# A change to a kernel

A Trainium2 kernel in raw Bass. Each change is traced through the code before it is run; then its result is given, and at the end why.

## The inputs

From the reference program:

~~~python
kernel_name = 'mk_flamingo_gated_d2_seqx_r8_ba23d6'
~~~

The reference program's inputs, by name, type and shape:

~~~text
x: float32 [2, 512, 128]
ctx_768: float32 [2, 77, 96]
g_xattn: float32 [2]
g_ffn: float32 [2]
L0_xattn_wq: float32 [128, 128]
L0_xattn_bq: float32 [128]
L0_xattn_wk: float32 [96, 128]
L0_xattn_bk: float32 [128]
L0_xattn_wv: float32 [96, 128]
L0_xattn_bv: float32 [128]
L0_xattn_wo: float32 [128, 128]
L0_xattn_bo: float32 [128]
L0_ffn_ew: float32 [6, 3]
L0_ffn_act_w: float32 [6]
L0_ffn_We: float32 [20, 128, 128]
L0_ffn_be: float32 [20, 128]
L0_ffn_Wq: float32 [6, 128, 128]
L0_ffn_Wk: float32 [6, 128, 128]
L0_ffn_Wv: float32 [6, 128, 128]
L0_ffn_Wo: float32 [6, 128, 128]
L0_ffn_ln_g: float32 [128]
L0_ffn_ln_b: float32 [128]
L1_xattn_Wq: float32 [128, 128]
L1_xattn_bq: float32 [128]
L1_xattn_Wk: float32 [96, 128]
L1_xattn_bk: float32 [128]
L1_xattn_Wv: float32 [96, 128]
L1_xattn_bv: float32 [128]
L1_xattn_Wo: float32 [128, 128]
L1_xattn_bo: float32 [128]
L1_ffn_w_router: float32 [128, 64]
L1_ffn_b_router: float32 [64]
L1_ffn_we_gate: float32 [64, 128, 64]
L1_ffn_we_up: float32 [64, 128, 64]
L1_ffn_we_down: float32 [64, 64, 128]
L1_ffn_ws_gate: float32 [128, 64]
L1_ffn_ws_up: float32 [128, 64]
L1_ffn_ws_down: float32 [64, 128]
~~~

## The kernel

This version passes the check below. Parts that the changes do not touch are left out, as marked.

~~~python
import concourse.bass as bass
from concourse import mybir
from contextlib import ExitStack
def flamingo_gated_two_layer(
    nc,
    x, ctx_t, g_all,
    x_wq, x_wkv, x_wo, x_bqk, x_bvo,
    f_wpost, f_wk, f_wv, f_ew, f_be, f_actw, ln_gb,
    w_router, b_router, moe_gate, moe_up, moe_down, sh_gate_up, sh_down,
    c_ident, c_ident_bf, c_sel_x, c_sel_f, c_sel_e, c_ident_h,
    out,
):
    f32, bf16, f16 = mybir.dt.float32, mybir.dt.bfloat16, mybir.dt.float16
    u32 = mybir.dt.uint32
    ALU = mybir.AluOpType
    ACT = mybir.ActivationFunctionType
    AX = mybir.AxisListType
    D = 128
    NT = x.shape[1]
    CH = 4
    QW = NT * 128 // CH
    B = 2
    SQ = NT * 128 // B
    SK = ctx_t.shape[2]
    DC = ctx_t.shape[1]
    NN = 6
    G = 4
    ROWS_M = 96
    KR = ROWS_M + 3 * G
    NP = 32
    NE = 64
    FE = 64
    SHIFT = 2048.0
    QPART = (0, 0, 0, 1, 1, 2)
    KPART = (0, 1, 2, 0, 1, 0)
    HEADS = {'X': 16, 'F': 8}
    DH = {'X': 8, 'F': 16}
    KT = {'X': 1, 'F': 4}
    KW = {'X': SK, 'F': 128}
    PR = 4
    def x_slots(L, extras, follow):
        n = 4 * CH
        slots = dict(extras)
        def put(q, *steps):
            slots[q] = list(slots.get(q, [])) + list(steps)
        for s in range(2 * CH):
            put(2 * s + 3, ('otT', 'X', L, s))
            if s % 2:
                put(2 * s + 4, ('ctxT', 'X', L, s // 2))
                put(2 * s + 5, ('wox', L, s // 2))
                for k, steps in enumerate(follow(s // 2)):
                    put(2 * s + 5 + k, *steps)
        st = []
        for q in range(-4, max(slots) + 1):
            if 0 <= q < n:
                st.append(('st', 'X', L, q // 2, q % 2, 0))
            if q + 4 < n:
                at = ('X', L, (q + 4) // 2, q % 2)
                st += [('s',) + at + (t,) for t in (0, 1)] + [('mp',) + at]
            if 0 <= q + 3 < n:
                at = ('X', L, (q + 3) // 2, (q + 3) % 2)
                st += [('mT',) + at, ('md',) + at]
            if 0 <= q - 1 < n:
                st.append(('pv', 'X', L, (q - 1) // 2, (q - 1) % 2, 0))
                if q % 2 == 0:
                    st.append(('otc', 'X', L, (q - 1) // 2))
            st += slots.get(q, [])
        return st
    def x_keys(L, b):
        return [[('xk', L, b), ('ks', 'X', L, b)], [('xv', L, b)], [('kw', 'X', L, b)], [('kr', 'X', L, b)]]
    def x_query(L, i):
        return [[('ls', 'X', L, i)], [('ln', 'X', L, i)], [('xT', 'X', L, i)], [('xq', L, i), ('qs', 'X', L, i)], [('qw', 'X', L, i)], [('qr', 'X', L, i)]]
    def f_query(i):
        b = i // 2
        go = [[('ls', 'F', 0, i)], [('ln', 'F', 0, i)], [('xT', 'F', 0, i)], [('we', 0, i)], [('wq', 0, i), ('qs', 'F', 0, i)], [], [], [], []]
        if i < CH - 1:
            go[5] += [('qw', 'F', 0, i)]
            go[6] += [('qr', 'F', 0, i)]
        if i % 2:
            go[5] += [('ka', 0, b)]
            go[6] += [('kb', 0, b), ('ks', 'F', 0, b)]
            go[7] += [('kw', 'F', 0, b)]
            go[8] += [('kr', 'F', 0, b)]
        if i == 1:
            go[7] += [('va', 0, 0)]
            go[8] += [('vb', 0, 0)]
        return go
    def m_rows(i):
        return [[('ls', 'M', 0, i)], [('ln', 'M', 0, i)], [('xT', 'M', 0, i)]]
    def f_tiles(s, g):
        return [('s', 'F', 0, s, g, j) for j in range(8)]
    def f_slot(s, extras={}):
        c, i = divmod(s, CH)
        last = CH * NN - 1
        st = []
# ... lines 96 to 99 left out
        at = {4: (0, 1, 5, 7), 2: (0, 7), 0: ()}[len(jobs)]
# ... lines 101 to 154 left out
                st.append(('otc', 'F', 0, s - 1))
        return st
    flat = lambda groups: [st for group in groups for st in group]
    before = [('init',)] + [('ls', 'X', 0, i) for i in range(CH)] + flat(x_keys(0, 0))
    for i in range(CH):
        before += [('ln', 'X', 0, i), ('xT', 'X', 0, i)]
    for i in range(CH):
        before += [('xq', 0, i), ('qs', 'X', 0, i), ('qw', 'X', 0, i)] + ([('qr', 'X', 0, i - 1)] if i else [])
    before += [('qr', 'X', 0, CH - 1)] + flat(x_keys(0, 1))
    more = {k + 2: group for k, group in enumerate(x_keys(1, 0) + x_keys(1, 1))}
    more[10] = [('we_first',)]
    more[20] = f_tiles(0, 0) + [('mp', 'F', 0, 0, 0)]
    more[21] = f_tiles(0, 1) + [('mT', 'F', 0, 0, 0), ('md', 'F', 0, 0, 0), ('mp', 'F', 0, 0, 1)]
    late = {}
    for k, group in enumerate(f_query(CH - 1)):
        late[0, max(k - 3, 0)] = late.get((0, max(k - 3, 0)), []) + group
    late[0, 6] = [('wl_k', 1)]
    before += x_slots(0, more, lambda i: f_query(i) if i < CH - 1 else []) + f_slot(0, late)
    turns = [sum((f_slot(CH * c + i) for i in (1, 2, 3, 4)), []) for c in range(NN - 1)]
    tail = {}
    for i in range(CH):
        go = [[('fin', i)], [('fl', i)]] + x_query(1, i)
        for k, group in enumerate(go):
            s_, p_ = divmod(8 * (CH * (NN - 1) + 1 + i) + 5 + k, 8)
            tail.setdefault((s_, p_), []).extend(group)
    after = sum((f_slot(CH * (NN - 1) + i, tail) for i in (1, 2, 3)), [])
    n = CH * NN
    after += [('pv', 'F', 0, n - 1, 1, 3), ('otc', 'F', 0, n - 1)]
    early = {-4: tail.get((n, 0), []), -3: [('otT', 'F', 0, n - 1)] + tail.get((n, 1), []), -2: [('ctxT', 'F', 0, n - 1)] + tail.get((n, 2), []),
             -1: [('wo', NN - 1, CH - 1)] + tail.get((n, 3), []) + tail.get((n, 4), [])}
    for k in range(5, 16):
        early[k - 5] = tail.get((n + k // 8, k % 8), [])
    after += x_slots(1, early, m_rows) + [('moe',)]
    everything = before + sum(turns, []) + after
    MISC = ('xk', 'xv', 'xT', 'xq', 'mT', 'otT', 'ctxT', 'wox', 'wo', 'we', 'wq', 'va', 'vb', 'ka', 'kb', 'fin')
    def keys_sem(way, st):
        return f'k_{way}{st[-1]}' if st[1] == 'F' else f'kx_{way}{st[-2]}{st[-1]}'
    RING = 3
    bank_of, bank_before, held = {}, {}, {}
    for part in [before] + turns + [after]:
        for n, st in enumerate(st for st in part if st[0] == 's' or st[0] in MISC):
# ... lines 196 to 198 left out
    def written(st):
        return f'bank_written{bank_of[st]}'
    def read(st):
        return f'bank_read{bank_of[st]}'
    group_at = {st[1:]: n for n, st in enumerate(st for st in everything if st[0] == 'mp')}
    def rows_sem(st):
        return f'm_in{group_at[st[1:5]] % 8}' if st[0] in ('md', 'st') else None
# ... lines 206 to 219 left out
    level, total, ordinal = {}, {}, {}
    for st in everything:
        ordinal[st] = total.setdefault(st[0], 0)
        total[st[0]] += 1
        for name, by in signals(st):
            total[name] = total.get(name, 0) + by
            level[name, st] = total[name]
    per_turn = {}
    for st in turns[0]:
        for name, by in signals(st):
            per_turn[name] = per_turn.get(name, 0) + by
    def count(name, st, turn):
        return level[name, st] if turn is None else turn * per_turn[name] + (level[name, st] - per_turn[name])
    def dyn(v, turn):
        return v if turn is None else turn + (v - 1)
    kv_split_of = {}
    with ExitStack() as ctx:
        def sb(name, shape, dt=f32):
            return ctx.enter_context(nc.sbuf_tensor(name, shape, dt))
        def pb(name, shape):
            return ctx.enter_context(nc.psum_tensor(name, shape, f32))
        def sem(name):
            return ctx.enter_context(nc.semaphore(name))
        X = sb("x_tok", [128, NT, D])
        NODE = sb("node_t", [128, NN + 1, NT * 128])
        QA = [sb(f"qa{i}", [128, 16, QW], bf16) for i in range(CH)]
        KAF = [sb(f"kaf{b}", [128, 8, SQ], bf16) for b in (0, 1)]
        KAX = [[sb(f"kax{L}{b}", [128, 16, SK], bf16) for b in (0, 1)] for L in (0, 1)]
        VFB = sb("vf", [128, 2, 4, 8, 32])
        VF = [VFB[:, b, :, :, :] for b in (0, 1)]
        SELE = VFB[:, :, :, :, :].rearrange("p b k h d -> p (b k h d)").bitcast(f16).rearrange("p (e n) -> p e n", n=128)
        VX = [[sb(f"vx{L}{b}", [128, 16, 32]) for b in (0, 1)] for L in (0, 1)]
        PT = [sb(f"pt{n}", [128, G, QW]) for n in range(PR)]
        NM = [sb(f"nm{n}", [128, 2, G]) for n in range(4)]
        MR = [sb(f"mr{n}", [128, 2, G]) for n in range(4)]
        MP = [sb(f"mp{n}", [128, 2, 3, G], bf16) for n in range(4)]
        MT = [sb(f"mt{n}", [3 * G, QW], bf16) for n in range(4)]
        OTS = [sb(f"ots{n}", [128, 2, QW]) for n in range(2)]
        REC = [sb(f"rec{n}", [128, 2, 8]) for n in range(2)]
        CTX = [sb(f"ctx{n}", [128, 2, D]) for n in range(2)]
        CTXT = [sb(f"ctxt{n}", [128, QW]) for n in range(2)]
        QT = [sb(f"qt{i}", [128, QW]) for i in range(CH)]
        QX = [sb(f"qx{n}", [128, QW]) for n in range(2)]
        QP = [sb(f"qp{n}", [128, 3, QW], bf16) for n in range(2)]
        QR = sb("qr", [128, QW])
        KIN = sb("kin", [128, SQ])
        KX = sb("kx", [128, SQ])
        KP = sb("kp", [128, 3, SQ], bf16)
        ZERO = sb("zero", [128, 2], bf16)
        KRS = sb("krs", [128, SQ])
        BNS = [sb(f"bns{n}", [128, 2, 6]) for n in range(CH)]
        MV = [sb(f"mv{n}", [128, 2, 2]) for n in range(CH)]
        VE = [sb(f"ve{n}", [128, 2]) for n in range(CH)]
        RSTD = [sb(f"rstd{n}", [128, 2]) for n in range(CH)]
        FT = [sb(f"ft{n}", [128, 2, D]) for n in range(2)]
        XN = [sb(f"xn{n}", [128, 2, D]) for n in range(2)]
        NEGHALF = sb("neghalf", [128, 2])
        CT = sb("ctx_in", [DC, B, SK])
        XW = sb("xw", [128, 2, 4, D])
        XB = sb("xb", [128, 2, 2])
        XBV = sb("xbv", [128, 2, 2, D])
        WPOST = sb("wpost", [128, 3, D])
        WK = sb("wk", [128, 2, D])
        WV = sb("wv", [128, 2, D])
        EW = sb("ew", [128, 3 * NN])
        BE = sb("be", [128, 3 * NN])
        EWBE = sb("ewbe", [128, 3 * NN])
        ACTW = sb("actw", [128, NN])
        GALL = sb("gall", [128, 4])
        TG = sb("tg", [128, 4])
        LNGB = sb("lngb", [128, 2, D])
        IDENT = sb("ident", [128, 128])
        IDB = sb("identb", [128, 128], bf16)
        IDH = sb("identh", [128, 128], f16)
        WR = sb("wr", [128, NE])
        BR = sb("br", [128, NE])
        WG = sb("wg", [128, NE * FE])
        WU = sb("wu", [128, NE * FE])
        WS = sb("ws", [128, 2 * FE])
        WD = NODE[:, 1:5, :].rearrange("p a t -> p (a t)")
        WSD = NODE[0:FE, 5, 0:D]
        MSC = [NODE[:, 6, 0:512], NODE[:, 6, 512:1024]]
        def qa_f32(i, lo, n):
            return QA[i][:, :, :].rearrange("p h t -> p (h t)").bitcast(f32)[:, lo:lo + n]
        ST = [pb(f"st{n}", [128, G, QW]) for n in range(2)]
        OT = pb("ot", [128, 2, QW])
        BANK = [pb(f"bank{n}", [128, 512]) for n in range(RING)]
        names = ['load_x', 'load_c', 'load_w', 'load_f', 'load_m', 'load_d', 'zeroed', 'ready', 'dve_step', 'act_step', 'pool_step',
                 'tg_ready', 'gu_done', 'silu_done', 'ht_done', 'wb_done', 'y_done', 'yt_copied', 'y_tok', 'y_added', 'out_done',
                 'log_done', 'sig_done', 'w_ready', 'wT_done', 'wT_copied'] + [n for n in total if n not in {s[0] for s in everything}]
        sems = {n: sem(n) for n in dict.fromkeys(names)}
        qd = [nc.dram_tensor(f"q_parts{i}", (3, 128, QW), bf16, kind="Internal").ap() for i in range(CH)]
        kd = [nc.dram_tensor(f"k_parts{b}", (3, 128, SQ), bf16, kind="Internal").ap() for b in (0, 1)]
        kdx = [[nc.dram_tensor(f"kx_parts{L}{b}", (3, 128, SK), bf16, kind="Internal").ap() for b in (0, 1)] for L in (0, 1)]
        block = ctx.enter_context(nc.Block())
        def prior(kind, st, back=1):
            n = ordinal[st] - back
            return by_ordinal[kind][n] if n >= 0 else None
        by_ordinal = {}
        for s_ in everything:
            by_ordinal.setdefault(s_[0], []).append(s_)
        tile_order = by_ordinal['st']
        group_order = by_ordinal['mp']
        def chain_of(kind, s):
            return s // 2 if kind == 'X' else s % CH
        def head0(kind, s, g):
            return (8 * (s % 2) if kind == 'X' else 0) + G * g
        def run(eng, emit, after_loop=lambda: None):
# ... lines 328 to 338 left out
            for st in after:
                emit(st, None)
        def node(idx, lo, n, turn_expr=None):
            if isinstance(idx, int):
                return NODE[:, idx, lo:lo + n]
            return NODE[:, :, :].rearrange("p a t -> p (a t)")[:, bass.ds(idx * (NT * 128) + lo, n)]
        def prior_otc(kind, L, s):
            n = ordinal['otc', kind, L, s]
            return by_ordinal['otc'][n - 1] if n else None
        WP = QA[3][:, 0:4, :].rearrange("p h t -> p (h t)").bitcast(f16).rearrange("p (t a e) -> p t a e", t=NT, a=2)
        WT = QA[3][:, 4:8, :].rearrange("p h t -> p (h t)").bitcast(f16)
        SG = [qa_f32(0, 0, 512), qa_f32(0, 512, 512)]
        T1 = [qa_f32(0, 1024, 512), qa_f32(0, 1536, 512)]
        HT = [qa_f32(1, 0, 512), qa_f32(1, 512, 512)]
        YT = qa_f32(1, 1024, 1024)
        def r3(i, lo):
            return qa_f32(i, lo, 512).rearrange("p (t e) -> p t e", t=NT)
        SC, SWB, GT, EQ = (r3(2, 512 * n) for n in range(4))
        MSK, CUM, ONE = r3(3, 1024), r3(3, 1536), MSC[1]
        M8 = MSC[0].rearrange("p (t g k) -> p t g k", t=NT, g=8)
        SM = MSC[1]
        @block.tensor
        def _(pe):
            W = lambda name, st, turn: pe.wait_ge(sems[name], count(name, st, turn))
            def emit(st, turn):
                k = st[0]
                bank = BANK[bank_of.get(st, 0)]
                if (k == 's' or k in MISC) and bank_before[st]:
                    W(read(bank_before[st]), bank_before[st], turn)
                if k == 'init':
                    pe.wait_ge(sems['load_c'], 16 * 12)
                    pe.wait_ge(sems['load_w'], 16 * 3)
                    pe.wait_ge(sems['ready'], 1)
                elif k == 'xk':
                    _, L, b = st
                    nc.tensor.matmul(bank[:, 0:SK], XW[0:DC, L, 1, :], CT[:, b, :], start=True, stop=True).then_inc(sems[written(st)], 1)
                elif k == 'xv':
# ... lines 376 to 417 left out
                elif k == 'st':
                    _, kind, L, s, g, kt = st
                    i = chain_of(kind, s)
                    b = i // 2
                    n = ordinal[st]
                    if n >= 2:
                        W('exp_done', tile_order[n - 2], turn)
                    if kt == 0:
                        W(rows_sem(st), ('md', kind, L, s, g), turn)
                    for r in range(G):
                        h = head0(kind, s, g) + r
                        if kind == 'X':
                            last = nc.tensor.matmul(ST[n % 2][0:SK, r, :], KAX[L][b][0:KR, h, :], QA[i][0:KR, h, :], start=True, stop=True)
                        else:
                            last = nc.tensor.matmul(ST[n % 2][:, r, :], KAF[b][0:KR, h, 128 * kt:128 * kt + 128], QA[i][0:KR, h, :], start=True, stop=True)
                    last.then_inc(sems['st_done'], 1)
                elif k == 'pv':
# ... lines 435 to 437 left out
                    tile = ('st',) + st[1:]
# ... lines 439 to 481 left out
                    _, c, i = st
                    W(read(('ctxT', 'F', 0, CH * c + i)), ('ctxT', 'F', 0, CH * c + i), turn)
                    if i == 0:
                        W('wpost_in', ('wl_post', c), turn)
                    nc.tensor.matmul(bank[:, 0:QW], WPOST[:, 0, :], CTXT[i % 2][:, :], start=True, stop=True).then_inc(sems[written(st)], 1)
                elif k == 'we_first':
                    pe.wait_ge(sems['load_f'], 16 * 8)
                elif k == 'we':
                    _, c, i = st
                    made = ('wo', c - 1, i) if c else ('xT', 'F', 0, i)
                    W(read(made), made, turn)
                    src = node(dyn(c, turn), QW * i, QW)
                    nc.tensor.matmul(bank[:, 0:QW], WPOST[:, 1, :], src, start=True, stop=True).then_inc(sems[written(st)], 1)
                elif k == 'wq':
                    _, c, i = st
                    W(read(('we', c, i)), ('we', c, i), turn)
                    nc.tensor.matmul(bank[:, 0:QW], WPOST[:, 2, :], QT[i][:, :], start=True, stop=True).then_inc(sems[written(st)], 1)
                elif k == 'ka':
                    _, c, b = st
                    if c and b == 0:
                        W('wk_in', ('wl_k', c), turn)
                    nc.tensor.matmul(bank[:], WK[:, 0, :], node(dyn(c, turn) // (NN - 1), SQ * b, SQ), start=True, stop=True).then_inc(sems[written(st)], 1)
                elif k == 'kb':
                    W(read(('ka',) + st[1:]), ('ka',) + st[1:], turn)
# ... lines 506 to 516 left out
                elif k == 'fin':
                    i = st[1]
                    W(read(('wo', NN - 1, i)), ('wo', NN - 1, i), turn)
                    for t in (0, 1):
                        last = nc.tensor.transpose(bank[:, 128 * t:128 * t + 128], node(NN, QW * i + 128 * t, 128), IDENT[:])
                    last.then_inc(sems[written(st)], 1)
                elif k == 'moe':
                    pe_moe()
            def pe_moe():
                for use in held.values():
                    W(read(use), use, None)
                for i in range(CH):
                    W(read(('xT', 'M', 0, i)), ('xT', 'M', 0, i), None)
                pe.wait_ge(sems['load_m'], 16 * 5)
                for t in range(NT):
                    last = nc.tensor.matmul(BANK[2][:, NE * t:NE * t + NE], node(0, 128 * t, 128), WR[:, :], start=(t == 0), stop=True, skip_group_check=True)
                last.then_inc(sems['log_done'], 1)
                pe.wait_ge(sems['w_ready'], 1)
                mh = BANK[2][:, :].bitcast(f16)
                for t in range(NT):
                    last = nc.tensor.transpose(mh[:, 128 * t:128 * t + 128], WP[:, t, :, :].rearrange("p a e -> p (a e)"), IDH[:])
                last.then_inc(sems['wT_done'], 1)
                pe.wait_ge(sems['wT_copied'], 1)
                pe.wait_ge(sems['load_d'], 48)
                def down(n):
                    p, h = divmod(n, 2)
                    rows = 128 if p < NP else FE
                    pe.wait_ge(sems['ht_done'], n + 1)
                    y = OT[:, :, :].rearrange("p a t -> p (a t)") if h == 0 else BANK[2][:, :]
                    w = WD[:, 128 * p:128 * p + 128] if p < NP else WSD
                    last = nc.tensor.matmul(y, w, HT[n % 2][0:rows, :], start=(p == 0), stop=(p == NP))
                    if p == NP:
                        last.then_inc(sems['y_done'], 1)
                for n in range(2 * NP + 2):
# ... lines 551 to 553 left out
                    if n >= 2:
                        pe.wait_ge(sems['ht_done'], n - 1)
                    if p < NP:
                        nc.tensor.matmul(gb, WG[:, 128 * p:128 * p + 128], tok, start=True, stop=True).then_inc(sems['gu_done'], 1)
                        nc.tensor.matmul(ub, WU[:, 128 * p:128 * p + 128], tok, start=True, stop=True)
                        nc.tensor.matmul(BANK[n % 2][:], SELE[:, p, :], WT[:, 512 * h:512 * h + 512], start=True, stop=True).then_inc(sems['wb_done'], 1)
                    else:
                        nc.tensor.matmul(gb[0:FE, :], WS[:, 0:FE], tok, start=True, stop=True).then_inc(sems['gu_done'], 1)
                        nc.tensor.matmul(ub[0:FE, :], WS[:, FE:2 * FE], tok, start=True, stop=True).then_inc(sems['wb_done'], 1)
                    if n >= 1:
                        down(n - 1)
                down(2 * NP + 1)
                pe.wait_ge(sems['yt_copied'], 2)
                for t in range(NT):
                    y = (ST[0] if t < 4 else ST[1])[:, 0:2, :].rearrange("p a t -> p (a t)")
                    last = nc.tensor.transpose(y[:, 128 * (t % 4):128 * (t % 4) + 128], YT[:, 128 * t:128 * t + 128], IDENT[:])
                    if t % 4 == 3:
                        last.then_inc(sems['y_tok'], 1)
            run(pe, emit)
        @block.scalar
        def _(act):
            W = lambda name, st, turn: act.wait_ge(sems[name], count(name, st, turn))
            def emit(st, turn):
                k = st[0]
                bank = BANK[bank_of.get(st, 0)]
                if k == 'init':
                    act.wait_ge(sems['load_c'], 16 * 12)
                    act.wait_ge(sems['load_w'], 16 * 3)
                    nc.scalar.activation(TG[:], GALL[:], ACT.Tanh).then_inc(sems['tg_ready'], 1)
                elif k == 'xk':
                    _, L, b = st
                    W(written(st), st, turn)
                    if ordinal[st]:
                        o = by_ordinal['ks'][ordinal[st] - 1]
                        W(keys_sem('out', o), ('kw',) + o[1:], turn)
                    nc.scalar.activation(KP[:, 0, 0:SK], bank[:, 0:SK], ACT.Identity, bias=XB[:, L, 1:2])
                    nc.scalar.activation(KX[:, 0:SK], bank[:, 0:SK], ACT.Identity, bias=XB[:, L, 1:2]).then_inc(sems[read(st)], 1)
                elif k == 'xT':
                    i = st[3]
                    W(written(st), st, turn)
                    nc.scalar.activation(node(0, QW * i, QW), bank[:, 0:QW], ACT.Copy).then_inc(sems[read(st)], 1)
                elif k in ('xq', 'wq'):
                    W(written(st), st, turn)
                    q = ('qs', 'X' if k == 'xq' else 'F') + st[1:]
# ... lines 598 to 648 left out
            def act_moe():
                act.wait_ge(sems['log_done'], 1)
                nc.scalar.activation(SC, BANK[2][:, :].rearrange("p (t e) -> p t e", t=NT), ACT.Tanh, scale=0.5).then_inc(sems['sig_done'], 1)
                act.wait_ge(sems['wT_done'], 1)
                nc.scalar.activation(WT, BANK[2][:, :].bitcast(f16), ACT.Copy).then_inc(sems['wT_copied'], 1)
                for n in range(2 * NP + 2):
                    rows = 128 if n // 2 < NP else FE
                    act.wait_ge(sems['gu_done'], n + 1)
                    nc.scalar.activation(SG[n % 2][0:rows, :], ST[n % 2][0:rows, 0:2, :].rearrange("p a t -> p (a t)"), ACT.Silu).then_inc(sems['silu_done'], 1)
                act.wait_ge(sems['y_done'], 2)
                nc.scalar.activation(YT[:, 0:512], OT[:, :, :].rearrange("p a t -> p (a t)"), ACT.Copy).then_inc(sems['yt_copied'], 1)
            run(act, emit)
        @block.vector
        def _(dve):
            W = lambda name, st, turn: dve.wait_ge(sems[name], count(name, st, turn))
            steps_in_turn = [0]
            done = [0, 0]
            def link(ins, turn):
                ins.then_inc(sems['dve_step'], 1)
                done[0] += 1
                v = done[0]
                if turn is not None:
                    v = v + turn * dve_per_turn
                dve.wait_ge(sems['dve_step'], v)
            dve_per_turn = sum({'mp': 3, 'otT': 1}.get(s_[0], 0) for s_ in turns[0])
            def emit(st, turn):
                k = st[0]
                bank = BANK[bank_of.get(st, 0)]
                if k == 'init':
                    for b in (0, 1):
                        nc.vector.memset(VF[b][:, :, :, 16:32], 1.0)
                    nc.vector.memset(NEGHALF[:], -0.5)
                    for L in (0, 1):
                        for b in (0, 1):
                            link(nc.vector.memset(VX[L][b][:, :, :], 1.0), turn)
                    dve.wait_ge(sems['load_c'], 16 * 12)
                    dve.wait_ge(sems['load_f'], 16 * 8)
                    link(nc.vector.tensor_tensor(EWBE[:], EW[:], BE[:], ALU.mult), turn)
                    nc.vector.memset(REC[0][:, :, :], 0.0).then_inc(sems['ready'], 1)
                    dve.wait_ge(sems['load_x'], 16)
                    dve.wait_ge(sems['tg_ready'], 1)
                elif k == 'xv':
                    _, L, b = st
                    W(written(st), st, turn)
# ... lines 693 to 724 left out
                elif k == 'otT':
# ... lines 726 to 733 left out
                    c = CTX[i % 2][:, :, lo:lo + 8 * d].rearrange("p t (h e) -> p t h e", h=8)
                    nc.vector.tensor_tensor(c, o[:, :, :, 0:d], REC[n % 2][:, :, :].unsqueeze(3).broadcast_to([128, 2, 8, d]), ALU.mult).then_inc(sems[read(st)], 1)
                elif k == 'wox':
                    _, L, i = st
# ... lines 738 to 743 left out
                elif k == 'wo':
                    _, c, i = st
                    W(written(st), st, turn)
                    nc.vector.scalar_tensor_tensor(node(dyn(c, turn) + 1, QW * i, QW), bank[:, 0:QW], ACTW[:, bass.ds(dyn(c, turn), 1)], QT[i][:, :], ALU.mult, ALU.add).then_inc(sems[read(st)], 1)
                elif k == 'we':
                    _, c, i = st
                    W(written(st), st, turn)
                    col = dyn(c, turn) * 3
                    nc.vector.tensor_scalar(QT[i][:, :], bank[:, 0:QW], BE[:, bass.ds(col, 1)], EW[:, bass.ds(col, 1)], ALU.add, ALU.mult).then_inc(sems[read(st)], 1)
                elif k in ('ka', 'va'):
                    _, c, b = st
                    W(written(st), st, turn)
                    col = dyn(c, turn) * 3 + (1 if k == 'ka' else 2)
                    nc.vector.tensor_scalar(KIN[:], bank[:], BE[:, bass.ds(col, 1)], EW[:, bass.ds(col, 1)], ALU.add, ALU.mult).then_inc(sems[read(st)], 1)
                elif k == 'fin':
                    i = st[1]
# ... lines 760 to 768 left out
                elif k == 'moe':
                    dve_moe()
            def stats(src, eps, i, turn):
                for t in (0, 1):
                    last = nc.vector.bn_stats(BNS[i][:, t, :], src[t])
                link(last, turn)
                for t in (0, 1):
                    last = nc.vector.bn_aggr(MV[i][:, t, :], BNS[i][:, t, :])
                link(last, turn)
                nc.vector.tensor_scalar(VE[i][:], MV[i][:, :, 1], eps, None, ALU.add).then_inc(sems['var_ready'], 1)
            def last_norm(i, turn):
                n = i % 2
                y, xx = FT[n][:, :, :], X[:, 2 * i:2 * i + 2, :]
                for t in (0, 1):
                    last = nc.vector.tensor_scalar(FT[n][:, t, :], FT[n][:, t, :], MV[i][:, t, 0:1], RSTD[i][:, t:t + 1], ALU.subtract, ALU.mult)
                link(last, turn)
                link(nc.vector.tensor_tensor(y, y, LNGB[:, 0, :].unsqueeze(1).broadcast_to([128, 2, D]), ALU.mult), turn)
                link(nc.vector.tensor_tensor(y, y, LNGB[:, 1, :].unsqueeze(1).broadcast_to([128, 2, D]), ALU.add), turn)
                link(nc.vector.scalar_tensor_tensor(xx, y, TG[:, 2:3], xx, ALU.mult, ALU.add), turn)
            def first_of(sel, gt, eq, cum, src, thr, k, width, flat):
                n = NT
                b = thr.unsqueeze(2).broadcast_to([128, n, width])
# ... lines 791 to 800 left out
            NEED = SM[:, 0:8]
            ONES64 = SM[:, 8:72]
            GS = SM[:, 72:136].rearrange("p (t g) -> p t g", t=NT)
            GG = [SM[:, 136 + 64 * a:200 + 64 * a].rearrange("p (t g) -> p t g", t=NT) for a in range(4)]
            M8G = SM[:, 392:456].rearrange("p (t g) -> p t g", t=NT)
            SUM = SM[:, 456:464]
            def dve_moe():
                dve.wait_ge(sems['sig_done'], 1)
                link(nc.vector.memset(ONES64, 1.0), None)
                link(nc.vector.tensor_scalar(SC, SC, 0.5, 0.5, ALU.mult, ALU.add), None)
# ... lines 811 to 833 left out
                link(nc.vector.tensor_tensor(SC, SC, WP[:, :, 0, :], ALU.subtract), None)
                nc.vector.tensor_scalar(WP[:, :, 1, :], SC, SHIFT, None, ALU.mult).then_inc(sems['w_ready'], 1)
                for n in range(2 * NP + 2):
                    shared = n // 2 == NP
                    rows = FE if shared else 128
                    dve.wait_ge(sems['wb_done'], n + 1)
                    dve.wait_ge(sems['silu_done'], n + 1)
                    u = ST[n % 2][0:rows, 2:4, :].rearrange("p a t -> p (a t)")
                    if shared:
                        nc.vector.tensor_tensor(HT[n % 2][0:rows, :], SG[n % 2][0:rows, :], u, ALU.mult).then_inc(sems['ht_done'], 1)
                    else:
                        link(nc.vector.tensor_tensor(T1[n % 2], SG[n % 2], u, ALU.mult), None)
                        nc.vector.tensor_tensor(HT[n % 2], T1[n % 2], BANK[n % 2][:], ALU.mult).then_inc(sems['ht_done'], 1)
                dve.wait_ge(sems['y_done'], 2)
                nc.vector.tensor_copy(YT[:, 512:1024], BANK[2][:]).then_inc(sems['yt_copied'], 1)
                for h in (0, 1):
                    dve.wait_ge(sems['y_tok'], h + 1)
                    y = ST[h][:, 0:2, :].rearrange("p a t -> p (a t)")
                    xx = X[:, 4 * h:4 * h + 4, :].rearrange("p t d -> p (t d)")
                    nc.vector.scalar_tensor_tensor(xx, y, TG[:, 3:4], xx, ALU.mult, ALU.add).then_inc(sems['y_added'], 1)
            def after_loop():
                done[0] += (NN - 2) * dve_per_turn
            run(dve, emit, after_loop)
        @block.gpsimd
        def _(pool):
            W = lambda name, st, turn: pool.wait_ge(sems[name], count(name, st, turn))
            done = [0]
            pool_per_turn = sum({'qs': 2, 'ks': 2}.get(s_[0], 0) for s_ in turns[0])
            def link(ins, turn):
                ins.then_inc(sems['pool_step'], 1)
                done[0] += 1
                pool.wait_ge(sems['pool_step'], done[0] if turn is None else done[0] + turn * pool_per_turn)
            def parts(src, p, r, signal, turn):
                link(nc.gpsimd.tensor_tensor(r, src, p[0], ALU.subtract), turn)
                link(nc.gpsimd.tensor_tensor(p[1], r, ZERO[:, 0:1].broadcast_to([128, r.shape[1]]), ALU.add), turn)
                nc.gpsimd.tensor_tensor(p[2], r, p[1], ALU.subtract).then_inc(signal, 1)
            def emit(st, turn):
                k = st[0]
                if k == 'init':
                    for L in (0, 1):
                        for b in (0, 1):
                            nc.gpsimd.memset(KAX[L][b][:, :, :], 0.0).then_inc(sems['zeroed'], 1)
                    for i in range(CH):
                        nc.gpsimd.memset(QA[i][:, :, :].rearrange("p h t -> p (h t)").bitcast(u32), 0).then_inc(sems['zeroed'], 1)
                    link(nc.gpsimd.memset(ZERO[:, :], 0.0), turn)
                elif k in ('ls', 'fin'):
                    i = st[-1]
                    W('var_ready', st, turn)
                    nc.gpsimd.tensor_tensor(RSTD[i][:], VE[i][:], NEGHALF[:], ALU.pow).then_inc(sems['rstd_ready'], 1)
                elif k == 'qs':
                    _, kind, c, i = st
                    n = ordinal[st]
                    W(read(('xq', c, i) if kind == 'X' else ('wq', c, i)), ('xq', c, i) if kind == 'X' else ('wq', c, i), turn)
                    if n:
                        W('q_split', by_ordinal['qs'][n - 1], turn)
                    parts(QX[n % 2][:], [QP[n % 2][:, a, :] for a in range(3)], QR[:], sems['q_split'], turn)
                elif k == 'ks':
                    _, kind, c, b = st
                    n = ordinal[st]
                    W(read(('xk', c, b) if kind == 'X' else ('kb', c, b)), ('xk', c, b) if kind == 'X' else ('kb', c, b), turn)
                    w = SK if kind == 'X' else SQ
                    if n:
                        W('k_split', by_ordinal['ks'][n - 1], turn)
                    parts(KX[:, 0:w], [KP[:, a, 0:w] for a in range(3)], KRS[:, 0:w], sems['k_split'], turn)
            def after_loop():
                done[0] += (NN - 2) * pool_per_turn
            run(pool, emit, after_loop)
        @block.sync
        def _(sp):
            W = lambda name, st, turn: sp.wait_ge(sems[name], count(name, st, turn))
            def blocks(dst, dram, order, d, heads, sem_, w):
                for j in range(6):
                    sp.dma_start(dst[d * j:d * j + d, 0:heads, 0:w], dram[order[j]].rearrange("(h d) t -> d h t", d=d)).then_inc(sem_, 16)
            def emit(st, turn):
                k = st[0]
                if k == 'init':
                    sp.dma_start(X[:, :, :], x).then_inc(sems['load_x'], 16)
                    for dst, src in ((CT[:, :, :], ctx_t.rearrange("b d s -> d b s")), (XB[:, :, :], x_bqk), (XBV[:, :, :, :], x_bvo), (GALL[:], g_all),
                                     (IDENT[:], c_ident), (IDB[:], c_ident_bf), (IDH[:], c_ident_h)):
                        sp.dma_start(dst, src).then_inc(sems['load_c'], 16)
                    sp.dma_start(XW[:, :, 0, :], x_wq).then_inc(sems['load_w'], 16)
                    sp.dma_start(XW[:, :, 3, :], x_wo).then_inc(sems['load_w'], 16)
                    sp.dma_start(XW[0:DC, :, 1:3, :], x_wkv).then_inc(sems['load_w'], 16)
                    sp.wait_ge(sems['zeroed'], 4)
                    for L in (0, 1):
                        for b in (0, 1):
                            sp.dma_start(KAX[L][b][ROWS_M:KR, :, :], c_sel_x).then_inc(sems['load_c'], 16)
                    sp.dma_start(LNGB[:, :, :], ln_gb).then_inc(sems['load_c'], 16)
                    for dst, src in ((EW[:], f_ew), (BE[:], f_be), (ACTW[:], f_actw), (WPOST[:, :, :], f_wpost[0]), (WK[:, :, :], f_wk[0]), (WV[:, :, :], f_wv[0]),
                                     (KAF[0][ROWS_M:KR, :, :], c_sel_f), (KAF[1][ROWS_M:KR, :, :], c_sel_f)):
                        sp.dma_start(dst, src).then_inc(sems['load_f'], 16)
                elif k == 'we_first':
                    for dst, src in ((WR[:], w_router), (BR[:], b_router), (WG[:], moe_gate), (WU[:], moe_up), (WS[:], sh_gate_up)):
                        sp.dma_start(dst, src).then_inc(sems['load_m'], 16)
                elif k == 'qw':
                    _, kind, c, i = st
                    qs = ('qs',) + st[1:]
                    W('q_split', qs, turn)
                    sp.dma_start(qd[i].rearrange("a p t -> p a t"), QP[ordinal[qs] % 2][:, :, :]).then_inc(sems[f'q_out{i}'], 16)
                elif k == 'qr':
                    _, kind, c, i = st
                    if kind == 'X' and c == 0 and i == 0:
                        sp.wait_ge(sems['zeroed'], 8)
                    W(f'q_out{i}', ('qw',) + st[1:], turn)
                    blocks(QA[i], qd[i], QPART, DH[kind], HEADS[kind], sems[f'q_in{i}'], QW)
                elif k == 'kw':
# ... lines 940 to 958 left out
                elif k == 'md':
# ... lines 960 to 962 left out
                    W(read(('mT',) + st[1:]), ('mT',) + st[1:], turn)
                    sp.dma_start(QA[i][ROWS_M:KR, h:h + G, :], MT[n][:, :].unsqueeze(1).broadcast_to([3 * G, G, QW])).then_inc(sems[rows_sem(st)], 16)
                elif k == 'wl_post':
                    c = st[1]
                    src = wrow(f_wpost, dyn(c + 1, turn))
                    W(written(('wq', c, CH - 1)), ('wq', c, CH - 1), turn)
                    sp.wait_ge(sems['load_f'], 16 * 8)
                    sp.dma_start(WPOST[:, :, :], src).then_inc(sems['wpost_in'], 16)
                elif k == 'wl_v':
                    c = st[1]
                    src = wrow(f_wv, dyn(c, turn))
                    W(written(('vb', c - 1, 1)), ('vb', c - 1, 1), turn)
                    sp.wait_ge(sems['load_f'], 16 * 8)
                    sp.dma_start(WV[:, :, :], src).then_inc(sems['wv_in'], 16)
                elif k == 'wl_k':
                    c = st[1]
                    src = wrow(f_wk, dyn(c, turn))
                    W(written(('kb', c - 1, 1)), ('kb', c - 1, 1), turn)
                    sp.wait_ge(sems['load_f'], 16 * 8)
                    sp.dma_start(WK[:, :, :], src).then_inc(sems['wk_in'], 16)
                elif k == 'fin' and st[1] == CH - 1:
                    W(read(st), st, turn)
                    sp.dma_start(SELE, c_sel_e).then_inc(sems['load_d'], 16)
                    sp.dma_start(WD, moe_down).then_inc(sems['load_d'], 16)
                    sp.dma_start(WSD, sh_down).then_inc(sems['load_d'], 16)
                elif k == 'moe':
                    for h in (0, 1):
                        sp.wait_ge(sems['y_added'], h + 1)
                        sp.dma_start(out[:, 4 * h:4 * h + 4, :], X[:, 4 * h:4 * h + 4, :]).then_inc(sems['out_done'], 16)
                    sp.wait_ge(sems['out_done'], 32)
            def wrow(w, c):
                if isinstance(c, int):
                    return w[c]
                return w.rearrange("c p a n -> (c p) a n")[bass.ds(sp.snap(c * 128), 128)]
            run(sp, emit)
LOOP = True
_OUT = ((2, 512, 128), 'float32')
def kernel(**inputs):
# ... lines 1001 to 1006 left out
    NT, D = 8, 128
    def rows(v, n=128):
        return np.ascontiguousarray(np.broadcast_to(v, (n,) + v.shape))
# ... lines 1010 to 1015 left out
    def side(*m):
        return np.stack(m, axis=1)
# ... lines 1018 to 1061 left out
    for name, arr in arrays:
        arr = np.ascontiguousarray(arr)
        feeds[f"in_{name}"] = arr
        ap = nc.dram_tensor(f"in_{name}", arr.shape, _mybir.dt.from_np(arr.dtype), kind="ExternalInput").ap()
        args[name] = ap.bitcast(_mybir.dt.bfloat16) if arr.dtype == np.uint16 else ap
    out = nc.dram_tensor("out_x", (NT, 128, D), _mybir.dt.float32, kind="ExternalOutput").ap()
# ... lines 1068 to 1071 left out
~~~

## The check

Each version is built for the chip and then run in the instruction-level simulator with its race detector on. The run must end, and the outputs must be finite and agree with the reference within bounds. A version can fail by a data race, a semaphore race, a deadlock, NaN or inf, wrong values, a read of memory that it has not written, or a refusal by the build. The simulator fills memory that was never written with NaN and refuses most reads of bytes that still belong to an earlier tile.

## Change 1, to the kernel above

~~~diff
--- before.py
+++ after.py
@@ -158,17 +158,22 @@
     before = [('init',)] + [('ls', 'X', 0, i) for i in range(CH)] + flat(x_keys(0, 0))
     for i in range(CH):
         before += [('ln', 'X', 0, i), ('xT', 'X', 0, i)]
-    for i in range(CH):
-        before += [('xq', 0, i), ('qs', 'X', 0, i), ('qw', 'X', 0, i)] + ([('qr', 'X', 0, i - 1)] if i else [])
-    before += [('qr', 'X', 0, CH - 1)] + flat(x_keys(0, 1))
-    more = {k + 2: group for k, group in enumerate(x_keys(1, 0) + x_keys(1, 1))}
+    def first_query(i):
+        return [[('xq', 0, i), ('qs', 'X', 0, i)], [('qw', 'X', 0, i)], [('qr', 'X', 0, i)]]
+    before += flat(first_query(0))
+    more = {}
+    for at, groups in ((-4, first_query(1)), (-3, x_keys(0, 1)), (0, first_query(2)), (3, first_query(3))):
+        for k, group in enumerate(groups):
+            more[at + k] = more.get(at + k, []) + group
     more[10] = [('we_first',)]
     more[20] = f_tiles(0, 0) + [('mp', 'F', 0, 0, 0)]
     more[21] = f_tiles(0, 1) + [('mT', 'F', 0, 0, 0), ('md', 'F', 0, 0, 0), ('mp', 'F', 0, 0, 1)]
     late = {}
     for k, group in enumerate(f_query(CH - 1)):
         late[0, max(k - 3, 0)] = late.get((0, max(k - 3, 0)), []) + group
-    late[0, 6] = [('wl_k', 1)]
+    late[0, 6] = late.get((0, 6), []) + [('wl_k', 1)]
+    for k in range(4):
+        late[0, 2 * k + 1] = late.get((0, 2 * k + 1), []) + [('load_gate', k)]
     before += x_slots(0, more, lambda i: f_query(i) if i < CH - 1 else []) + f_slot(0, late)
     turns = [sum((f_slot(CH * c + i) for i in (1, 2, 3, 4)), []) for c in range(NN - 1)]
     tail = {}
@@ -177,6 +182,10 @@
         for k, group in enumerate(go):
             s_, p_ = divmod(8 * (CH * (NN - 1) + 1 + i) + 5 + k, 8)
             tail.setdefault((s_, p_), []).extend(group)
+    first = CH * (NN - 1) + 1
+    for k, group in enumerate(x_keys(1, 0) + x_keys(1, 1) + [[('load_up', k)] for k in range(4)] + [[('load_down', k)] for k in range(4)]):
+        at = divmod(8 * first + k + 2, 8)
+        tail[at] = tail.get(at, []) + group
     after = sum((f_slot(CH * (NN - 1) + i, tail) for i in (1, 2, 3)), [])
     n = CH * NN
     after += [('pv', 'F', 0, n - 1, 1, 3), ('otc', 'F', 0, n - 1)]
@@ -232,7 +241,6 @@
         return level[name, st] if turn is None else turn * per_turn[name] + (level[name, st] - per_turn[name])
     def dyn(v, turn):
         return v if turn is None else turn + (v - 1)
-    kv_split_of = {}
     with ExitStack() as ctx:
         def sb(name, shape, dt=f32):
             return ctx.enter_context(nc.sbuf_tensor(name, shape, dt))
@@ -283,7 +291,6 @@
         WV = sb("wv", [128, 2, D])
         EW = sb("ew", [128, 3 * NN])
         BE = sb("be", [128, 3 * NN])
-        EWBE = sb("ewbe", [128, 3 * NN])
         ACTW = sb("actw", [128, NN])
         GALL = sb("gall", [128, 4])
         TG = sb("tg", [128, 4])
@@ -304,7 +311,7 @@
         ST = [pb(f"st{n}", [128, G, QW]) for n in range(2)]
         OT = pb("ot", [128, 2, QW])
         BANK = [pb(f"bank{n}", [128, 512]) for n in range(RING)]
-        names = ['load_x', 'load_c', 'load_w', 'load_f', 'load_m', 'load_d', 'zeroed', 'ready', 'dve_step', 'act_step', 'pool_step',
+        names = ['load_x', 'load_c', 'load_sel', 'load_w', 'load_f', 'load_m', 'load_d', 'zeroed', 'ready', 'dve_step', 'act_step', 'pool_step',
                  'tg_ready', 'gu_done', 'silu_done', 'ht_done', 'wb_done', 'y_done', 'yt_copied', 'y_tok', 'y_added', 'out_done',
                  'log_done', 'sig_done', 'w_ready', 'wT_done', 'wT_copied'] + [n for n in total if n not in {s[0] for s in everything}]
         sems = {n: sem(n) for n in dict.fromkeys(names)}
@@ -366,7 +373,7 @@
                 if (k == 's' or k in MISC) and bank_before[st]:
                     W(read(bank_before[st]), bank_before[st], turn)
                 if k == 'init':
-                    pe.wait_ge(sems['load_c'], 16 * 12)
+                    pe.wait_ge(sems['load_c'], 16 * 7)
                     pe.wait_ge(sems['load_w'], 16 * 3)
                     pe.wait_ge(sems['ready'], 1)
                 elif k == 'xk':
@@ -422,6 +429,8 @@
                     n = ordinal[st]
                     if n >= 2:
                         W('exp_done', tile_order[n - 2], turn)
+                    if n == 0:
+                        pe.wait_ge(sems['load_sel'], 16 * 4)
                     if kt == 0:
                         W(rows_sem(st), ('md', kind, L, s, g), turn)
                     for r in range(G):
@@ -485,7 +494,7 @@
                         W('wpost_in', ('wl_post', c), turn)
                     nc.tensor.matmul(bank[:, 0:QW], WPOST[:, 0, :], CTXT[i % 2][:, :], start=True, stop=True).then_inc(sems[written(st)], 1)
                 elif k == 'we_first':
-                    pe.wait_ge(sems['load_f'], 16 * 8)
+                    pe.wait_ge(sems['load_f'], 16 * 9)
                 elif k == 'we':
                     _, c, i = st
                     made = ('wo', c - 1, i) if c else ('xT', 'F', 0, i)
@@ -527,7 +536,7 @@
                     W(read(use), use, None)
                 for i in range(CH):
                     W(read(('xT', 'M', 0, i)), ('xT', 'M', 0, i), None)
-                pe.wait_ge(sems['load_m'], 16 * 5)
+                pe.wait_ge(sems['load_m'], 16 * 11)
                 for t in range(NT):
                     last = nc.tensor.matmul(BANK[2][:, NE * t:NE * t + NE], node(0, 128 * t, 128), WR[:, :], start=(t == 0), stop=True, skip_group_check=True)
                 last.then_inc(sems['log_done'], 1)
@@ -537,7 +546,7 @@
                     last = nc.tensor.transpose(mh[:, 128 * t:128 * t + 128], WP[:, t, :, :].rearrange("p a e -> p (a e)"), IDH[:])
                 last.then_inc(sems['wT_done'], 1)
                 pe.wait_ge(sems['wT_copied'], 1)
-                pe.wait_ge(sems['load_d'], 48)
+                pe.wait_ge(sems['load_d'], 16 * 6)
                 def down(n):
                     p, h = divmod(n, 2)
                     rows = 128 if p < NP else FE
@@ -577,7 +586,7 @@
                 k = st[0]
                 bank = BANK[bank_of.get(st, 0)]
                 if k == 'init':
-                    act.wait_ge(sems['load_c'], 16 * 12)
+                    act.wait_ge(sems['load_c'], 16 * 7)
                     act.wait_ge(sems['load_w'], 16 * 3)
                     nc.scalar.activation(TG[:], GALL[:], ACT.Tanh).then_inc(sems['tg_ready'], 1)
                 elif k == 'xk':
@@ -661,7 +670,6 @@
         @block.vector
         def _(dve):
             W = lambda name, st, turn: dve.wait_ge(sems[name], count(name, st, turn))
-            steps_in_turn = [0]
             done = [0, 0]
             def link(ins, turn):
                 ins.then_inc(sems['dve_step'], 1)
@@ -681,9 +689,7 @@
                     for L in (0, 1):
                         for b in (0, 1):
                             link(nc.vector.memset(VX[L][b][:, :, :], 1.0), turn)
-                    dve.wait_ge(sems['load_c'], 16 * 12)
-                    dve.wait_ge(sems['load_f'], 16 * 8)
-                    link(nc.vector.tensor_tensor(EWBE[:], EW[:], BE[:], ALU.mult), turn)
+                    dve.wait_ge(sems['load_c'], 16 * 7)
                     nc.vector.memset(REC[0][:, :, :], 0.0).then_inc(sems['ready'], 1)
                     dve.wait_ge(sems['load_x'], 16)
                     dve.wait_ge(sems['tg_ready'], 1)
@@ -917,14 +923,23 @@
                     sp.wait_ge(sems['zeroed'], 4)
                     for L in (0, 1):
                         for b in (0, 1):
-                            sp.dma_start(KAX[L][b][ROWS_M:KR, :, :], c_sel_x).then_inc(sems['load_c'], 16)
-                    sp.dma_start(LNGB[:, :, :], ln_gb).then_inc(sems['load_c'], 16)
+                            sp.dma_start(KAX[L][b][ROWS_M:KR, :, :], c_sel_x).then_inc(sems['load_sel'], 16)
                     for dst, src in ((EW[:], f_ew), (BE[:], f_be), (ACTW[:], f_actw), (WPOST[:, :, :], f_wpost[0]), (WK[:, :, :], f_wk[0]), (WV[:, :, :], f_wv[0]),
-                                     (KAF[0][ROWS_M:KR, :, :], c_sel_f), (KAF[1][ROWS_M:KR, :, :], c_sel_f)):
+                                     (LNGB[:, :, :], ln_gb), (KAF[0][ROWS_M:KR, :, :], c_sel_f), (KAF[1][ROWS_M:KR, :, :], c_sel_f)):
                         sp.dma_start(dst, src).then_inc(sems['load_f'], 16)
                 elif k == 'we_first':
-                    for dst, src in ((WR[:], w_router), (BR[:], b_router), (WG[:], moe_gate), (WU[:], moe_up), (WS[:], sh_gate_up)):
+                    for dst, src in ((WR[:], w_router), (BR[:], b_router), (WS[:], sh_gate_up)):
                         sp.dma_start(dst, src).then_inc(sems['load_m'], 16)
+                elif k in ('load_gate', 'load_up'):
+                    dst, src = (WG, moe_gate) if k == 'load_gate' else (WU, moe_up)
+                    lo, n = st[1] * (NE * FE // 4), NE * FE // 4
+                    sp.dma_start(dst[:, lo:lo + n], src[:, lo:lo + n]).then_inc(sems['load_m'], 16)
+                elif k == 'load_down':
+                    a, n = st[1], NT * 128
+                    if a == 0:
+                        W(written(('va', NN - 1, 1)), ('va', NN - 1, 1), turn)
+                        sp.dma_start(WSD, sh_down).then_inc(sems['load_d'], 16)
+                    sp.dma_start(WD[:, a * n:a * n + n], moe_down[:, a * n:a * n + n]).then_inc(sems['load_d'], 16)
                 elif k == 'qw':
                     _, kind, c, i = st
                     qs = ('qs',) + st[1:]
@@ -966,25 +981,23 @@
                     c = st[1]
                     src = wrow(f_wpost, dyn(c + 1, turn))
                     W(written(('wq', c, CH - 1)), ('wq', c, CH - 1), turn)
-                    sp.wait_ge(sems['load_f'], 16 * 8)
+                    sp.wait_ge(sems['load_f'], 16 * 9)
                     sp.dma_start(WPOST[:, :, :], src).then_inc(sems['wpost_in'], 16)
                 elif k == 'wl_v':
                     c = st[1]
                     src = wrow(f_wv, dyn(c, turn))
                     W(written(('vb', c - 1, 1)), ('vb', c - 1, 1), turn)
-                    sp.wait_ge(sems['load_f'], 16 * 8)
+                    sp.wait_ge(sems['load_f'], 16 * 9)
                     sp.dma_start(WV[:, :, :], src).then_inc(sems['wv_in'], 16)
                 elif k == 'wl_k':
                     c = st[1]
                     src = wrow(f_wk, dyn(c, turn))
                     W(written(('kb', c - 1, 1)), ('kb', c - 1, 1), turn)
-                    sp.wait_ge(sems['load_f'], 16 * 8)
+                    sp.wait_ge(sems['load_f'], 16 * 9)
                     sp.dma_start(WK[:, :, :], src).then_inc(sems['wk_in'], 16)
                 elif k == 'fin' and st[1] == CH - 1:
                     W(read(st), st, turn)
                     sp.dma_start(SELE, c_sel_e).then_inc(sems['load_d'], 16)
-                    sp.dma_start(WD, moe_down).then_inc(sems['load_d'], 16)
-                    sp.dma_start(WSD, sh_down).then_inc(sems['load_d'], 16)
                 elif k == 'moe':
                     for h in (0, 1):
                         sp.wait_ge(sems['y_added'], h + 1)
~~~

### Trace

1. The hunks in order.
 - Schedule of `before`: X queries 1 to 3 of layer 0 and `x_keys(0,1)` move into `more` at q = -4 to 5. `x_keys(1,*)` leaves `more`. `late` gets four `load_gate` steps.
 - `tail`: gets `x_keys(1,0)`, `x_keys(1,1)`, four `load_up` and four `load_down`.
 - `kv_split_of`, `EWBE` and `steps_in_turn` go. The semaphore `load_sel` is added.
 - Tensor init: `load_c` 12 to 7. First `st`: waits `load_sel` 64. `we_first`: `load_f` 9. MoE: `load_m` 11, `load_d` 6.
 - Scalar init: `load_c` 7. Vector init: `load_c` 7, no `load_f` wait, no EWBE product.
 - Sync: the selector rows signal `load_sel`, `LNGB` signals `load_f`, the expert weights go in quarters, and `WD`/`WSD` move to `load_down`. Three `wl_*` waits become 9.

2. Counts. `load_c` is CT, XB, XBV, GALL, IDENT, IDB, IDH = 7, so 112. `load_sel` is 2 x 2 = 4, so 64. `load_f` is EW, BE, ACTW, WPOST, WK, WV, LNGB, KAF twice = 9, so 144. `load_m` is WR, BR, WS plus 4 gate and 4 up = 11, so 176. `load_d` is SELE, WSD and 4 of WD = 6, so 96. Every wait is for the full total. The Trainium skill's page on DMA says that partial values do not show which bytes have landed; no wait here is for a partial value.

3. Queries of layer 0. At trip q, `x_slots` emits `s` for s = (q+4)//2, and chain = s//2, so chain i starts at q = 4i-4: -4, 0, 4, 8. `qr` for chain 0 is in `before` ahead of the slots. `first_query(1)` is at -4, -3, -2, so its `qr` is at -2, before 0. `first_query(2)` ends at 2, before 4. `first_query(3)` ends at 5, before 8. The range begins at -4, so no negative key is dropped. The `s` wait on `q_in` is left out; order in the list is sound.

4. Keys (0,1) sit at -3, -2, -1, 0. Chain 2, the first with b = 1, starts its `s` at q = 4. `xk` waits for the write-out of the previous `ks`, X 0 0, whose `kw` comes earlier in `before`. KX and KP are therefore free before they are rewritten.

5. Query buffers. Do F queries overtake X queries in `QX[n % 2]`? `follow` starts at 2s+5 with s = 1, q = 7, and its `wq` is at 11; the last `xq` is at 3. Ordinals stay X 0..3, then F. `xT` of F chain 0 rewrites node 0 columns 0:256 at q = 9, long after `xq` 0. It waits for its own `written`, which the tensor queue gives after that matmul; the skill's TensorE page has matmuls complete in program order.

6. Vector reads of EW and BE without the `load_f` wait. The first such reader is `we` 0. Its vector step waits `written(we)`. On the tensor queue `we_first` waits 144 first. `f_query(0)` has `we` at index 3, so q = 10, and `more[10]` holds `we_first`; `put` appends after the existing list. The order `we_first`, `we` holds, and EW, BE, ACTW, WPOST, WK, WV, LNGB and the KAF rows are all covered through it. LNGB is first read in `fl`.

7. Could a reader of the KAX selector rows 96:108 run before the new wait? The `st` matmul reads `0:KR` and follows the wait when n == 0. The `s` matmul comes earlier and its lines are left out. Rows 96: of QA receive the maxima that `s` itself produces, so `s` has use only for the rows below ROWS_M. This stays an unseen point.

8. Vector init. REC's memset now follows the VX memset links directly; each link waits for its own completion. `ready` still comes from the last memset. NEGHALF precedes the links and is read by Pool after `var_ready`. EWBE has no reader in the printed lines; lines 693-724 and others are left out. `dve_step` is counted by `done`, so one link fewer needs no constant changed.

9. Gate loads. `late[0, 1/3/5/7]` are appended to. Index 6 was empty: `f_query(3)` has 9 groups, so k-3 reaches 5. WG is read only in `pe_moe`, after 176. Quarter width 64·64/4 = 1024, four of them cover 4096. The same holds for WU.

10. Tail. The start is 8·21+2 = 170. Keys take 170..177, up loads 178..181, down loads 182..185, which is (22,6) to (23,1). All are in slots 21 to 23, which `after` runs through `f_slot`. X layer 1 starts after slot 23, past `kr` (1,1) at (22,1). KAX[1] and VX[1] have no other user in between.

11. KX/KP at the tail. `xk` (1,0) waits by ordinal for the previous `ks`, now an F one, through `keys_sem('out', o)`. Semaphore levels are computed from `everything`, so the moved steps move the counts. The turn template keeps two `ks` and its own predecessors. In the first layer `ka`, `kb`, `kw`, `kr` of b = 1 fall at positions 2 to 5 of slot 0. By that pattern the last F `kw` is in slot 20 at the latest, before (21,2). No wait on a later step appears. `f_slot` is partly left out.

12. WD is NODE 1..4. Who still reads these at (22,6)? `we` c reads node c, so nodes 1..4 end with c = 4. `ka`, for the c = 5 keys, reads node 5//5 = 1. The guard is `W(written(('va', NN - 1, 1)), ...)`. Values of b = 1 are needed by `pv` in slot 22, keys earlier, so `va` (5,1) should be the last reader and lie ahead of this point. Earlier matmuls have finished by its signal. The `wo` writers of nodes 1..4 are behind `we` reads that precede it.

13. WSD is node 5, partitions 0:64, columns 0:128. Its reader is `we` (5,0), which precedes `va` (5,1). Node 6 (`fin`, MSC) and node 0 (`xT`) are not touched. Later quarters follow on the same queue after the a == 0 wait. SELE still waits for `read(fin)`.

14. Bank ring. Each part assigns banks afresh and carries `bank_before`. The last use of a bank in `before` has the total as its level, so adding turns gives the end of the previous turn whatever `before` holds. Reads on one bank are serialised by that wait. Lines 196-198 are left out.

15. Legality and space. The quarter DMAs are plain 128-partition copies in SBUF from DRAM. EWBE is removed and no buffer is added. One semaphore more is added. `signals` for the new kinds is left out; `load_m` and `load_d` are in `names`.

16. Weighing. No fault follows from the printed lines. The riskiest new access is the write of `WD` over NODE 1..4 while the last F layer runs; the wait on `written(va, 5, 1)` closes it. Residual risk is in the unseen `s` rows, in `f_slot` and in hidden uses of EWBE. The forecast is a pass.

Verdict before the run: it passes the check (chance of passing: 82 in 100).

### Result

The version failed with a data race.

~~~text
RaceCondition: Single-core race (core 0)
WRITE(kp) without proper synchronization with prior op READ(kp) which is Pool instruction #149, but this WRITE is only synchronized with Pool instructions through #145.
Prior Instruction I-6316 :  PL TensorTensor wait:S[k_split]>=14 out=[dt.float32@krs_set:[[512, 128], [1, 77]]] in=[dt.float32@kx_set:[[512, 128], [1, 77]], dt.bfloat16@kp_set:[[1536, 128], [1, 77]]] op=AluOpType.subtract  update:S[pool_step]++1
Current Instruction I-3746 : ACT Activation wait:S[k_out0]>=16 out=[dt.bfloat16@kp_set:[[1536, 128], [1, 77]]] in=[dt.float32@bank2_set:[[512, 128], [1, 77]], dt.float32@xb_set+3:[[4, 128], [1, 1]], 1, 0] func=ActivationFunctionType.Identity 
~~~

## Trying a fix

The Pool read waits `k_split` >= 14, so it belongs to `ks` ordinal 14: after X 0 0, X 0 1 and twelve F steps, that is X 1 0. The Activation write of KP waits `k_out0` >= 16, the write-out of F 0 0. It is `xk` 1 1: its own ordinal, 3, minus 1 picks `by_ordinal['ks'][2]`. Before the change all X keys preceded the F keys, so both ordinals agreed; moving `x_keys(1, *)` into `tail` parted them. `xk` 1 0 likewise waits for X 0 1 instead of F 5 1. The wait needs the direct predecessor of the step's own `ks`. Indexing by that `ks` supplies it for both and keeps the new schedule. The printed Pool steps `qs` and `ks` already index by their own kind.

~~~diff
--- before.py
+++ after.py
@@ -594,5 +594,5 @@
                     W(written(st), st, turn)
                     if ordinal[st]:
-                        o = by_ordinal['ks'][ordinal[st] - 1]
+                        o = by_ordinal['ks'][ordinal['ks', 'X', L, b] - 1]
                         W(keys_sem('out', o), ('kw',) + o[1:], turn)
                     nc.scalar.activation(KP[:, 0, 0:SK], bank[:, 0:SK], ACT.Identity, bias=XB[:, L, 1:2])
~~~

`xk` 1 1 will wait for `kx_out10`, whose DMA follows `k_split` of X 1 0 and so all Pool reads of KP and KX. `xk` 1 0 will wait for the last F write-out on `k_out1`. That `kw` likely lies in the last turn, so no deadlock should arise. No count changes. The remaining risk is a fault hidden behind this one, in the early `WD` load or in left-out lines such as `kb`; a pass is expected. Chance of passing: 83 in 100.

The patched version passed the check.

The run confirms that indexing by the step's own `ks` removes the reported race and ends without a deadlock; the patched version was not run on a chip. It cures the fault and gives up only the overlap that was unsafe. That the write-out follows all Pool reads, as the forecast states outright, rests on the left-out `kw` lines. For `xk` (1,0), which comes before (1,1) on ScalarE, the failing run reported nothing. No other printed line shows the slip.

## Why change 1 failed

An ordinal may index another kind's list only while both kinds stand in matching order. `ordinal[st]` counts per kind. In the passing kernel the four X `ks` steps came first, in the order of the `xk` steps, and that protected the lookup. After the move the wait chosen for (1,1) is met long before, so ScalarE may overwrite `KP[:, 0, 0:SK]` while Pool still subtracts it. The Trainium skill's architecture page calls unsynchronised concurrent access to the same memory by independent engines a real hazard. A chip could corrupt the keys; not run.

The trace in hindsight. Step 11 went wrong: "`xk` (1,0) waits by ordinal for the previous `ks`, now an F one". It took the ordinal to be the one among `ks` steps, while the printed line is `if ordinal[st]:` with `st` an `xk`.

The same step's "Semaphore levels are computed from `everything`" does not help, since the wrong step was looked up. Step 4 used the same lookup only for (0,1), where both ordinals are 1 and the index is right. Step 16's "No fault follows from the printed lines" is false, since the printed lookup already picks wrong steps for the two `xk` steps of layer 1; it named the `WD` write as the riskiest access and missed this one.

To carry over. When steps of one kind are moved past steps of another kind, recompute every lookup that indexes one kind's list with another kind's ordinal, for every step that uses it, moved or not, and compare the selected step with the true last user of the shared buffer.
